# A change to a kernel

A Trainium2 kernel in raw Bass. Each change is traced through the code before it is run; then its result is given, and at the end why.

## The inputs

From the reference program:

~~~python
kernel_name = 'mk_xattn_ffn_d1_seqx_r8_f5a9f1'
~~~

The reference program's inputs, by name, type and shape:

~~~text
x: float32 [16, 256, 128]
ctx_1024: float32 [16, 64, 128]
L0_xattn_Wk: float32 [128, 128]
L0_xattn_Wv: float32 [128, 128]
L0_xattn_bv: float32 [128]
L0_xattn_Wq: float32 [128, 128]
L0_xattn_bq: float32 [128]
L0_xattn_Wo: float32 [128, 128]
L0_xattn_bo: float32 [128]
L0_ffn_Wr: float32 [128, 8]
L0_ffn_br: float32 [8]
L0_ffn_W1: float32 [8, 128, 512]
L0_ffn_b1: float32 [8, 512]
L0_ffn_g1: float32 [8, 512]
L0_ffn_be1: float32 [8, 512]
L0_ffn_W2: float32 [8, 512, 128]
L0_ffn_b2: float32 [8, 128]
L0_ffn_g2: float32 [8, 128]
L0_ffn_be2: float32 [8, 128]
~~~

## The kernel

This version passes the check below. Parts that the changes do not touch are left out, as marked.

~~~python
import concourse.bass as bass
import numpy as np
from concourse import mybir
from contextlib import ExitStack
F32, F16, BF16, U32, I32 = (mybir.dt.float32, mybir.dt.float16, mybir.dt.bfloat16, mybir.dt.uint32,
                            mybir.dt.int32)
ALU = mybir.AluOpType
ACT = mybir.ActivationFunctionType
AX = mybir.AxisListType
class Count:
    def __init__(self, sem):
        self.sem, self.n = sem, 0
    def up(self, ins):
        ins.then_inc(self.sem, 1)
        self.n += 1
def build(nc, A, out):
    P = 128
    B, S, D = A["x"].shape
    KEYS = A["ctx_1024"].shape[1]
    TOKENS = B * S
    TILES = TOKENS // P
    E, _, F = A["L0_ffn_W1"].shape
    K = 2
    FC = F // P
    GT = 4
    GROUPS = TILES // GT
    EPS = 1e-5
    SCALE = float(D) ** -0.5
    CTX_TILES = B * KEYS // P
# ... lines 30 to 39 left out
    FIRST = 2 * GT
    assert GT * P == 2 * S and 2 * KEYS == P
    ctx = ExitStack()
    with ctx:
        def sb(name, shape, dt=F32):
            return ctx.enter_context(nc.sbuf_tensor(name, shape, dt))
        def signal(name):
# ... lines 47 to 52 stand in the diff
        ctx_in = A["ctx_1024"].rearrange("b s d -> (b s) d").rearrange("(i p) d -> p i d", p=P)
        ans_v = answers[TRASH:, :].rearrange("(k p i) d -> p k i d", k=K, p=P)
        ones = sb("ones", [P, P])
        ones16 = sb("ones16", [P, P], F16)
        twos = sb("twos", [P, P])
# ... lines 58 to 64 stand in the diff
        onesb = sb("onesb", [P, P], BF16)
        iota_e = sb("iota_e", [P, GT, E])
        zero_rows = sb("zero_rows", [P, E + SPARE, ROW], F16)
# ... lines 68 to 77 left out
        woT = sb("woT", [P, D + E])
        wkq = sb("wkq", [P, D])
        wkq_st = sb("wkq_st", [P, 6])
        wkq_mv = sb("wkq_mv", [P, 2])
        wvo = sb("wvo", [P, D + E])
        bcol = sb("bcol", [P, 3])
        kb_col = sb("kb_col", [P, TILES])
# ... lines 85 to 90 stand in the diff
        sdT = [sb(f"sdT{n}", [c, P]) for n, c in enumerate((FIRST, TILES - FIRST))]
        rl = [kq[:, n * F // 2:(n + 1) * F // 2].bitcast(F16).rearrange("p (c n) -> p c n", c=FC) for n in range(2)]
        vo = sb("vo", [P, CTX_TILES, D + E])
        wr = sb("wr", [P, E])
        brow = sb("brow", [P, E])
        w1f = sb("w1f", [P, E * F])
        w2f = sb("w2f", [P, E * FC, D])
        w1h, w1l, w2h, w2l = ([sb(f"{name}_{c}", [P, E * P], F16) for c in range(FC)]
                              for name in ("w1h", "w1l", "w2h", "w2l"))
        w1_last = [t[:, :].bitcast(F32) for t in w2h + w2l]
        w2_mean = sb("w2_mean", [P, E * D])
# ... lines 102 to 107 left out
        w2_rows = sb("w2_rows", [2, E * D])
        c2 = sb("c2", [P, E * D])
        g2 = sb("g2", [P, E * D])
# ... lines 111 to 123 stand in the diff
        apart, apart2, within = (sb(name, [P, TILES]) for name in ("apart", "apart2", "within"))
        st = sb("st", [P, GT, 6])
        mv = sb("mv", [P, GT, 2])
# ... lines 127 to 193 left out
        w2_flat = w2f[:, :, :].rearrange("p c d -> p (c d)")
        HG = GROUPS // 2
        ya = [part_c(w1f if g < HG else w2_flat, g % HG, K) for g in range(GROUPS)]
        res = [t[:, :].bitcast(F32).rearrange("p (i d) -> p i d", i=GT) for t in w1h + w1l]
        H = E // 2
# ... lines 199 to 201 left out
        def flat(name):
            return A[name].rearrange("e f -> (e f)")
# ... lines 204 to 209 left out
        def unit(t, n):
            return t[n % FC][:, n // FC * H * P:(n // FC + 1) * H * P].rearrange("p (e f) -> p e f", e=H)
        def unit_in(t, n):
            return t.rearrange("p (e c f) -> p e c f", e=E, c=FC)[:, n // FC * H:(n // FC + 1) * H, n % FC, :]
# ... lines 214 to 234 left out
        def half(t, h):
            return t[:, h * H * D:(h + 1) * H * D]
# ... lines 237 to 244 left out
        base = bank[5][:, 64:64 + GT * E]
# ... lines 246 to 249 left out
        ld_wkq, ld_wv, ld_wo, ld_bq, ld_bvo, ld_br, ld_b1, ld_gb, ld_b2, ld_g2, ld_be2 = (
# ... lines 251 to 255 left out
        ld_w2 = [signal(f"ld_w2_{h}") for h in range(2)]
        s_ones, s_ident, s_zeros, s_const = (signal(n) for n in (
# ... lines 258 to 267 left out
        def from_act(eng, step):
            eng.wait_ge(c_setup, ACT_SETUP.index(step) + 1)
# ... lines 270 to 278 left out
        s_copy = [signal(f"pay_copy{n}") for n in range(2)]
        s_sc = [signal(f"scatter{n}") for n in range(2)]
        q_stat, q_root1, q_root2, q_max, q_sum, q_top, q_pos, q_scale, q_tab, q_gate = (signal(n) for n in (
            "chain_stat", "chain_root1", "chain_root2", "chain_max", "chain_sum", "chain_top", "chain_pos",
            "chain_scale", "chain_tables", "chain_gate"))
        s_gexp = signal("gate_exp")
        s_gate = signal("gates")
        s_diag, s_share, p_share, s_shareT, p_be2, s_be2 = (signal(n) for n in (
# ... lines 287 to 294 stand in the diff
        p_xsT, s_xsT, p_h, s_rh, s_rl, p_y, s_sum, s_s2, s_vv, s_std1, s_u, s_ur, s_st2, s_ag2, s_std2, s_w, \
            s_rs, s_z = (signal(n) for n in (
                "pe_xsT", "xsT", "pe_h", "r_hi", "r_lo", "pe_y", "sum", "square_diag", "var1", "std1",
                "affine", "relu2", "stats2", "aggr2", "std2", "gained", "rstd", "z"))
        s_row = [signal(f"rows{n}") for n in range(NX)]
        s_ans = [signal(f"answer{n}") for n in range(NZ)]
        s_ya = [signal(f"back{g}") for g in range(GROUPS)]
        s_first, q_res, s_res = signal("first_scaled"), signal("chain_combine"), signal("combined")
        s_out = signal("stored")
        def scattered(n):
# ... lines 305 to 317 stand in the diff
        def column(eng, reg, j, width):
            drop = BITS * (j % PACK) + (F // width).bit_length() - 1
            return eng.snap((reg >> drop) & ((E - 1) * width), min_val=0, max_val=(E - 1) * width)
        @block.sync
        def sync(eng):
            for h in range(2):
                tiles = slice(h * CTX_TILES // 2, (h + 1) * CTX_TILES // 2)
                eng.dma_start(cx[:, tiles, :], ctx_in[:, tiles, :]).then_inc(ld_ctx[h], 16)
            eng.dma_start(bcol[:, 0:1], A["L0_xattn_bq"].rearrange("(p o) -> p o", o=1)).then_inc(ld_bq, 16)
# ... lines 327 to 331 left out
            eng.dma_start(gb[0:NB, :], flat("L0_ffn_g1").rearrange("(c p) -> c p", p=P)).then_inc(ld_gb, 16)
            eng.dma_start(gb[NB:2 * NB, :], flat("L0_ffn_be1").rearrange("(c p) -> c p", p=P)).then_inc(ld_gb, 16)
            for h in range(2):
                eng.dma_start(w1f[:, h * H * F:(h + 1) * H * F].rearrange("p (e f) -> p e f", e=H),
                              A["L0_ffn_W1"][h * H:(h + 1) * H].rearrange("e d f -> d e f")).then_inc(ld_w1[h], 16)
                for e_ in range(h * H, (h + 1) * H):
# ... lines 338 to 349 stand in the diff
            for h in range(2):
                eng.wait_ge(ld_w1[h], 16 * (1 + H))
            eng.dma_start(w1f[D - 1:D, :], flat("L0_ffn_b1").rearrange("(o n) -> o n", o=1)).then_inc(ld_b1, 16)
            eng.wait_ge(s_const, 1)
# ... lines 354 to 361 stand in the diff
                eng.dma_start(slots[bass.ds(row, P), :], zero_rows[:, e_, :]).then_inc(s_zero, 16)
            eng.wait_ge(s_tab, 1)
# ... lines 364 to 377 left out
        def gpsimd(eng):
            eng.memset(ones[:, :], 1.0).then_inc(s_ones, 1)
            eng.wait_ge(s_ones, 1)
            eng.affine_select(out=ident[:, :], in_=ones[:, :], compare_op=ALU.is_equal, fill=0.0, base=0,
                              pattern=[[-1, P]], channel_multiplier=1).then_inc(s_ident, 1)
            eng.memset(ones16[:, :], 1.0)
            eng.memset(onesb[:, :], 1.0)
# ... lines 385 to 392 stand in the diff
                eng.memset(pay[n][:, 0, :, D - 1:D], 1.0)
                eng.memset(pay[n][:, 0, :, 2 * D - 1:2 * D], 0.0)
            for n in range(4):
                eng.memset(sd[n][:, :], 1.0)
            for n in range(3):
                eng.memset(rh[n][:, 0:2], 1.0)
                eng.memset(rh[n][:, 2:].rearrange("p (c n) -> p c n", c=FC)[:, :, P:], 1.0)
            eng.iota(iota_e[:, :, :], [[0, GT], [1, E]], base=0, channel_multiplier=0,
# ... lines 401 to 409 left out
            eng.memset(twos[:, :], 2.0).then_inc(s_ones, 1)
            eng.wait_ge(s_ones, 3)
            eng.affine_select(out=ident16[:, :], in_=ones16[:, :], compare_op=ALU.is_equal, fill=0.0, base=0,
                              pattern=[[-1, P]], channel_multiplier=1)
            for n in range(2):
                eng.affine_select(out=square_mask[n][:, 0:P], in_=ones[:, :], compare_op=ALU.is_equal, fill=0.0,
                                  base=0, pattern=[[-1, P]], channel_multiplier=1)
                eng.affine_select(out=square_mask[n][:, P + 1:], in_=twos[:, :], compare_op=ALU.is_equal, fill=0.0,
                                  base=0, pattern=[[-1, P]], channel_multiplier=1)
            eng.wait_ge(s_zeros, 1)
            eng.iota(zero_rows[:, :, 2 * D:].bitcast(U32)[:, :, 0], [[P, E + SPARE]], base=0, channel_multiplier=1)
            eng.affine_select(out=below[:, :], in_=onesb[:, :], compare_op=ALU.is_gt, fill=0.0, base=0,
                              pattern=[[1, P]], channel_multiplier=-1)
            eng.affine_select(out=not_below[:, :], in_=onesb[:, :], compare_op=ALU.is_ge, fill=0.0, base=0,
                              pattern=[[-1, P]], channel_multiplier=1)
            eng.affine_select(out=tri[:, :, :], in_=ones[0:1, 0:E * E].rearrange("p (a b) -> p a b", a=E),
                              compare_op=ALU.is_ge, fill=0.0, base=0, pattern=[[1, E], [-1, E]],
                              channel_multiplier=0).then_inc(s_const, 1)
            for n in range(2):
                c, first = (FIRST, 0) if n == 0 else (TILES - FIRST, FIRST)
                from_act(eng, f"key_bias{n}")
                for b in range(c // 2):
                    of_tile = kb[0:c, first // 2 + b:first // 2 + b + 1, :].to_broadcast([c, 2, KEYS])
                    t = eng.affine_select(out=kb_tile[n][:, 2 * b:2 * b + 2, :], in_=of_tile, compare_op=ALU.is_equal,
                                          fill=0.0, base=-2 * b, pattern=[[-1, 2], [0, KEYS]], channel_multiplier=1)
# ... lines 435 to 462 left out
        def tensor(eng):
            def mm(dst, lhsT, rhs, start=True, stop=True):
                return eng.matmul(dst, lhsT, rhs, start=start, stop=stop)
# ... lines 466 to 473 left out
            def keys(h):
                from_act(eng, "vb" if h else "ctxT0")
                to = bank[7 if h else 4][:, :]
# ... lines 477 to 481 left out
            def sd_rows(n):
                eng.wait_ge(s_sd, n + 1)
                tiles = slice(0, FIRST) if n == 0 else slice(FIRST, TILES)
                if n == 0:
                    from_act(eng, "ctxT0")
                c = tiles.stop - tiles.start
                ends(p_setup, PE_SETUP, f"sdT{n}", done,
# ... lines 489 to 498 stand in the diff
                           n == tiles[-1])
                ends(p_setup, PE_SETUP, f"values{v}", done, t)
# ... lines 501 to 543 left out
            def base_start():
                eng.wait_ge(s_const, 1)
                from_act(eng, "key_bias1")
                mm_beside(base, ones[0:1, :], as_row(region0[0:1, :], GT), True)
            def ranks(g):
                m = mask[g % 2]
                eng.wait_ge(s_mask, g + 1)
                mm_beside(base, below[:, :], m[:, :])
                for d in range(1, GT):
                    t = mm_beside(base[:, d * E:], onesb[:, :], m[:, 0:(GT - d) * E])
                t.then_inc(p_rank, 1)
            def base_next(g):
                m = mask[g % 2]
                eng.wait_ge(s_pos, g + 1)
                mm_beside(base, not_below[:, :], m[:, :])
                for d in range(1, GT):
                    t = mm_beside(base[:, 0:(GT - d) * E], onesb[:, :], m[:, d * E:])
                t.then_inc(p_base, 1)
            def gains():
                eng.wait_ge(ld_gb, 32)
                from_act(eng, "values0")
                ends(p_setup, PE_SETUP, "gains", done,
                     eng.transpose(bank[6][:, 0:2 * NB], gb[:, :], ident[0:2 * NB, 0:2 * NB]))
# ... lines 567 to 573 stand in the diff
                if part == 0:
# ... lines 575 to 581 stand in the diff
                    t = mm(bank[6 + h][0:2, at_d:at_d + D], gm[:, n, :], w2f[:, n, :], False,
# ... lines 583 to 596 stand in the diff
            ends(p_setup, PE_SETUP, "wkq", done, mm(bank[0][:, 0:D], WK, WQ))
            eng.wait_ge(s_ident, 1)
            ctxT(0)
            eng.wait_ge(ld_bq, 16)
            ends(p_setup, PE_SETUP, "key_col", done,
                 mm(bank[1][:, 0:TILES], WK, bcol[:, 0:1].to_broadcast([P, TILES])))
# ... lines 603 to 631 left out
            gains()
            base_start()
# ... lines 634 to 655 stand in the diff
                if n > 2:
                    base_next(n - 2)
                    ranks(n - 1)
                if n < GROUPS - 2:
# ... lines 660 to 679 stand in the diff
            def turn(j):
                eng.wait_ge(s_row[j % NX], 16 * (j // NX + 1))
                if j >= 2:
                    eng.wait_ge(s_xsT, j - 1)
                to = psX[j % 2][:, 0:P].bitcast(F16)
                for n in range(2):
                    t = eng.transpose(to[:, n * P:(n + 1) * P], xs[j % NX][:, n * D:(n + 1) * D], ident16[:, :])
                t.then_inc(p_xsT, 1)
            def up(j):
                addresses(j)
                hi, lo = xsT[j % 2][:, 0:P], xsT[j % 2][:, P:2 * P]
                eng.wait_ge(s_xsT, j + 1)
                if j >= 3:
                    eng.wait_ge(s_rl, j - 2)
                for c in range(FC):
                    dst = psH[j % 3][:, c * P:(c + 1) * P]
                    wh, wl = (chunk(t, j, c) for t in (w1h, w1l))
                    mm(dst, wh, hi, True, False)
                    mm(dst, wh, lo, False, False)
                    t = mm(dst, wl, hi, False, True)
                t.then_inc(p_h, 1)
# ... lines 701 to 742 left out
            for g in range(GROUPS):
                to = psX[g // HG][0:GT * E, g % HG * P:(g % HG + 1) * P]
# ... lines 745 to 751 left out
            for g in range(GROUPS):
# ... lines 753 to 756 left out
                mm(bank[2 + g % 6][:, :], shareT[:, g * P:(g + 1) * P], be2_diag[:, :]).then_inc(p_be2, 1)
        @block.scalar
        def scalar(eng):
            def copy(dst, src):
                return eng.activation(dst, src, ACT.Copy)
# ... lines 762 to 773 left out
                setup(f"sdT{n}", sdT[n][:, :], bank[2][0:sdT[n].shape[0], 256:256 + P])
            def values(v):
# ... lines 776 to 782 stand in the diff
            def root1_guess(n):
                tiles = slice(0, FIRST) if n == 0 else slice(FIRST, TILES)
                eng.wait_ge(s_var1, n + 1)
                root_guess(ve1[:, tiles], y1[:, tiles], s_guess1)
# ... lines 787 to 789 left out
            def xT_copy(g):
# ... lines 791 to 793 left out
                copy(xT[g % 2][:, :], bank[0][:, :]).then_inc(s_xT, 1)
            def probs(g):
# ... lines 796 to 798 left out
                for i in range(GT):
                    n, to = g * GT + i, by_place(i)
                    t = eng.activation(ex[:, to, :], bank[1][:, i * KEYS:(i + 1) * KEYS], ACT.Exp, bias=nmax[:, i:i + 1],
                                       scale=rstd1[:, n:n + 1], accum_out=psum_[:, to:to + 1])
                t.then_inc(s_prob, 1)
            def pT_copy(g):
                eng.wait_ge(p_pT, g + 1)
                if g >= 1:
                    eng.wait_ge(p_attn, g)
                copy(pT[:, :, :], bank[2][:, 0:2 * P].rearrange("p (q k) -> p q k", q=2)).then_inc(s_pT, 1)
# ... lines 809 to 814 left out
            def xt_(g):
# ... lines 816 to 819 left out
                for i in range(GT):
                    t = eng.activation(xt[:, i, :], x2[:, g * GT + i, 0:D], ACT.Identity, bias=nmr2[:, i:i + 1],
                                       scale=rstd2[:, i:i + 1])
                t.then_inc(s_xt, 1)
            def pay_hi(g):
# ... lines 825 to 827 left out
                if g == 0:
                    eng.wait_ge(s_const, 1)
                copy(pay[g % 2][:, 0, :, 0:D - 1], xt[:, :, 0:D - 1]).then_inc(s_hi, 1)
                copy(pay[g % 2][:, :, :, 2 * D:2 * D + 2].bitcast(U32)[:, :, :, 0],
                     home_row[:, :, g * GT:(g + 1) * GT]).then_inc(s_home, 1)
            def square_sum(col, src, room, c):
                eng.activation(room[c][:, :].rearrange("p (e f) -> p e f", e=E), of_chunk(src, c), ACT.Square,
                               accum_out=ss[:, col * FC + c:col * FC + c + 1]).then_inc(s_ss, 1)
            def w_down(n):
                eng.wait_ge(s_w2c, (n // FC + 1) * H)
                eng.activation(unit(w2h, n), unit_in(w2_flat, n), ACT.Copy, scale=sc[:, 1:2]).then_inc(s_w2h, 1)
            def w_up(n):
                eng.activation(unit(w1h, n), unit_in(w1f[:, :], n), ACT.Copy, scale=sc[:, 0:1]).then_inc(s_w1h, 1)
# ... lines 841 to 852 stand in the diff
            eng.dma_start(WO, A["L0_xattn_Wo"]).then_inc(ld_wo, 16)
            eng.dma_start(WV, A["L0_xattn_Wv"]).then_inc(ld_wv, 16)
            eng.dma_start(bcol[:, 1:2], A["L0_xattn_bv"].rearrange("(p o) -> p o", o=1)).then_inc(ld_bvo, 16)
            eng.dma_start(bcol[:, 2:3], A["L0_xattn_bo"].rearrange("(p o) -> p o", o=1)).then_inc(ld_bvo, 16)
            eng.dma_start(brow[:, :], row1("L0_ffn_br").to_broadcast([P, E])).then_inc(ld_br, 16)
            eng.wait_ge(s_ones, 2)
            eng.activation(gs[0:1, 0:1], ones[0:1, 0:1], ACT.Exp).then_inc(c_exp, 1)
# ... lines 860 to 877 left out
            for n in range(1, GROUPS + 1):
# ... lines 879 to 881 left out
                    probs(n)
                if n > 2:
# ... lines 884 to 889 stand in the diff
                    xT_copy(n + 1)
# ... lines 891 to 908 stand in the diff
                    square_sum(1, w2_flat, w1h, c)
                if n == min(UP_SQUARES):
                    eng.wait_ge(ld_b1, 16)
# ... lines 912 to 925 stand in the diff
            def turn_copy(j):
                eng.wait_ge(p_xsT, j + 1)
                if j >= 2:
                    eng.wait_ge(p_h, j - 1)
                copy(xsT[j % 2][:, :], psX[j % 2][:, 0:P].bitcast(F16)).then_inc(s_xsT, 1)
# ... lines 931 to 953 left out
            def std2(j):
# ... lines 955 to 957 left out
                eng.activation(sd2(j), mv2[j % 4][:, 1:2], ACT.Sqrt, bias=epsS[:, 1:2]).then_inc(s_std2, 1)
            def scaled(j):
# ... lines 960 to 962 left out
                eng.activation(z[j % NZ], w_[j % 3], ACT.Copy, scale=rs2(j)).then_inc(s_z, 1)
# ... lines 964 to 970 left out
            for p in range(SLOT_TILES + LAG2):
# ... lines 972 to 985 left out
                if p == SLOT_TILES + 1:
                    for h in range(2):
                        eng.wait_ge(p_share, h + 1)
                        eng.wait_ge(s_zero, 16 * (E + 1))
                        copy(shareT[:, h * HG * P:(h + 1) * HG * P], psX[h][0:GT * E, :]).then_inc(s_shareT, 1)
# ... lines 991 to 1001 left out
        def vector(eng):
            stat, root1, root2, smx, sums, tops, poss, scl, tabs, gat = (Count(q) for q in (
                q_stat, q_root1, q_root2, q_max, q_sum, q_top, q_pos, q_scale, q_tab, q_gate))
            def wkq_centred():
                wkq_ = Count(q_wkq)
                from_pe(eng, "wr_mean")
                eng.scalar_tensor_tensor(out=ident_wr[:, D:], in0=bank[6][:, 256:256 + E], scalar=-1.0 / D, in1=wr[:, :],
                                         op0=ALU.mult, op1=ALU.add).then_inc(c_wrc, 1)
# ... lines 1010 to 1030 left out
            def var1_(n):
                tiles = slice(0, FIRST) if n == 0 else slice(FIRST, TILES)
# ... lines 1033 to 1040 left out
                eng.scalar_tensor_tensor(out=ve1[:, tiles], in0=within[:, tiles], scalar=1.0 / D, in1=apart2[:, tiles],
                                         op0=ALU.mult, op1=ALU.add).then_inc(s_var1, 1)
            def root1_(n):
                tiles = slice(0, FIRST) if n == 0 else slice(FIRST, TILES)
# ... lines 1045 to 1052 left out
                eng.tensor_tensor(dev1[:, tiles], v, r, ALU.mult).then_inc(s_sd, 1)
                root1.up(eng.tensor_scalar(nrstd1[:, tiles], r, -1.0, None, ALU.mult))
            def max_(g):
# ... lines 1056 to 1062 left out
                eng.tensor_tensor(nmax[:, :], smax[:, :], nrstd1[:, g * GT:(g + 1) * GT], ALU.mult).then_inc(s_smax, 1)
            def normed(g):
                eng.wait_ge(s_prob, g + 1)
                sums.up(eng.reciprocal(rsum[:, :], psum_[:, :]))
                if g >= 1:
                    eng.wait_ge(p_pT, g)
                eng.wait_ge(q_sum, sums.n)
                eng.tensor_tensor(prob[:, :, :], ex[:, :, :], per_key(rsum[:, :]), ALU.mult).then_inc(s_norm, 1)
            def stats2(g):
# ... lines 1072 to 1082 left out
                eng.tensor_scalar(ve2[:, :], mv[:, :, 1], EPS, None, ALU.add).then_inc(s_var, 1)
# ... lines 1084 to 1105 left out
            def pay_lo(g):
                p = pay[g % 2]
                if g == 0:
                    eng.wait_ge(s_const, 1)
# ... lines 1110 to 1144 left out
            def gains():
                from_pe(eng, "gains")
                scl.up(eng.tensor_copy(gbT[:, :], bank[6][:, 0:2 * NB]))
                eng.tensor_scalar(gm[:, :, 0], bank[6][:, 0:NB], 1.0 / F, None, ALU.mult)
                eng.tensor_copy(gm[:, :, 1], bank[6][:, NB:2 * NB]).then_inc(s_gm, 1)
                eng.wait_ge(q_scale, scl.n)
                scl.up(eng.tensor_reduce(gmax[:, :], g1c[:, :], AX.X, ALU.max, apply_absolute_value=True))
                eng.wait_ge(q_scale, scl.n)
# ... lines 1153 to 1179 stand in the diff
                eng.tensor_tensor(cols(w1f, e_)[0:D - 1, :], cols(w1f, e_)[0:D - 1, :], w1_last[e_][0:D - 1, :],
                                  ALU.subtract).then_inc(s_w1x, 1)
            def w_centred(e_):
# ... lines 1183 to 1189 stand in the diff
                                                 in1=w2_mean[:, e_ * D:(e_ + 1) * D], op0=ALU.mult, op1=ALU.subtract)
                t.then_inc(s_w2c, 1)
            def w_down_lo(n):
                eng.wait_ge(s_w2h, n + 1)
                eng.scalar_tensor_tensor(out=unit(w2l, n), in0=unit_in(w2_flat, n), scalar=sc[:, 1:2], in1=unit(w2h, n),
                                         op0=ALU.mult, op1=ALU.subtract).then_inc(s_w2l, 1)
            def w_up_lo(n):
                eng.wait_ge(s_w1h, n + 1)
                eng.scalar_tensor_tensor(out=unit(w1l, n), in0=unit_in(w1f[:, :], n), scalar=sc[:, 0:1], in1=unit(w1h, n),
                                         op0=ALU.mult, op1=ALU.subtract).then_inc(s_w1l, 1)
            def tables():
                end = base[0:1, 0:E]
# ... lines 1202 to 1237 stand in the diff
                tabs.up(eng.tensor_scalar(sb_[:, :], sx[:, :], float(REGION), None, ALU.mult))
                eng.wait_ge(q_tab, tabs.n)
                eng.tensor_copy(packed[:, :], packf[:, :])
                tabs.up(eng.scalar_tensor_tensor(out=sa[:, :], in0=sa[:, :], scalar=float(P), in1=sb_[:, :],
                                                 op0=ALU.mult, op1=ALU.add))
# ... lines 1243 to 1247 left out
            def gates():
# ... lines 1249 to 1253 left out
                eng.tensor_tensor(gate[:, 1, :], ge_[:, :], gate[:, 0, :], ALU.mult).then_inc(s_gate, 1)
            def shares_():
                eng.wait_ge(s_gate, 1)
                for k in range(K):
                    by_expert = gate[:, k, :].rearrange("p (g i a) -> p g i a", g=GROUPS, a=1)
                    t = eng.tensor_tensor(shares[:, k, :, :, :], oh[:, :, k, :, :],
                                          by_expert.to_broadcast([P, GROUPS, GT, E]), ALU.mult)
                gat.up(t)
                eng.wait_ge(q_gate, gat.n)
# ... lines 1263 to 1274 stand in the diff
            var1_(0)
            root1_(0)
            stats1(2)
# ... lines 1278 to 1280 left out
            normed(0)
# ... lines 1282 to 1285 left out
            eng.wait_ge(s_const, 1)
            for n in range(1, GROUPS + 1):
                if 2 < n < GROUPS:
                    max_(n)
                stats2(n - 1)
# ... lines 1291 to 1313 stand in the diff
                weights(n, 3)
                if n == 1:
# ... lines 1316 to 1321 stand in the diff
            regs = [pack_reg(eng, q) for q in range(PACKS)]
            off = {}
            def r_lo(j):
# ... lines 1325 to 1327 left out
                eng.scalar_tensor_tensor(out=rl[j % 2][:, :, :], in0=psH[j % 3][:, :].rearrange("p (c n) -> p c n", c=FC),
                                         scalar=0.0, in1=rh_all(j), op0=ALU.max, op1=ALU.subtract).then_inc(s_rl, 1)
            def square_sums(j):
# ... lines 1331 to 1333 left out
                eng.tensor_tensor_reduce(squares[:, :], psY[j % 3][:, D:D + 2 * P + 1], square_mask[j % 2][:, :], 1.0, 0.0,
                                         ALU.mult, ALU.add, s2[j % 4][:, :]).then_inc(s_s2, 1)
# ... lines 1336 to 1339 left out
            def affine(j):
# ... lines 1341 to 1343 left out
                eng.scalar_tensor_tensor(out=u[j % 3], in0=psY[j % 3][:, 0:D], scalar=rs1(j),
                                         in1=c2[:, bass.ds(off[j], D)], op0=ALU.mult, op1=ALU.add).then_inc(s_u, 1)
# ... lines 1346 to 1353 left out
            def gained(j):
# ... lines 1355 to 1357 left out
                eng.scalar_tensor_tensor(out=w_[j % 3], in0=ur[j % 3], scalar=mv2[j % 4][:, 0:1],
                                         in1=g2[:, bass.ds(off[j], D)], op0=ALU.subtract, op1=ALU.mult).then_inc(s_w, 1)
# ... lines 1360 to 1416 left out
~~~

## The check

Each version is built for the chip and then run in the instruction-level simulator with its race detector on. The run must end, and the outputs must be finite and agree with the reference within bounds. A version can fail by a data race, a semaphore race, a deadlock, NaN or inf, wrong values, a read of memory that it has not written, or a refusal by the build. The simulator fills memory that was never written with NaN and refuses most reads of bytes that still belong to an earlier tile. The race detector takes semaphore waits and drains, with what follows from them, as order. Queue order serves between TensorE's matmuls and transposes, except in the row-tile case below; on another engine it does not order a compute instruction's write after an earlier compute instruction's read, whatever the distance. It also counts as data races, when nothing orders them, two engines on one PSUM bank and 32-partition quadrant, reads included; two matmuls from different row tiles of one tiling mode into one bank and quadrant; and two Pool instructions in which different Q7 cores both read or both write the same 16 partitions, the cores being counted from each operand's start partition. A wait on an engine's compute instruction covers its earlier compute instructions. Most reads of SBUF or PSUM bytes last written under another tensor's name are refused, padding included.

## Change 1, to the kernel above

~~~diff
--- before.py
+++ after.py
@@ -47,6 +47,7 @@
             return ctx.enter_context(nc.semaphore(name))
         bank = [ctx.enter_context(nc.psum_tensor(f"bank{i}", [P, 512], F32)) for i in range(8)]
         slots = nc.dram_tensor("slot_rows", (E * REGION + SPARE * P, ROW), F16).ap()
+        w2_sums = nc.dram_tensor("w2_sums", (2, E * D), F32).ap()
         answers = nc.dram_tensor("answers", (TRASH + K * TOKENS, D), F32).ap()
         x_in = A["x"].rearrange("b (p q) d -> p b (q d)", q=2)
         out_v = out.rearrange("b (p q) d -> p b q d", q=2)
@@ -58,7 +59,6 @@
         ident_wr = sb("ident_wr", [P, D + E])
         ident = ident_wr[:, 0:P]
         ident16 = sb("ident16", [P, P], F16)
-        pick_row = sb("pick_row", [2, 2, P])
         second = sb("second", [1, 2])
         below = sb("below", [P, P], BF16)
         not_below = sb("not_below", [P, P], BF16)
@@ -85,6 +85,8 @@
         vb_row = sb("vb_row", [1, D + E])
         kq = sb("kq", [P, CTX_TILES * P])
         kb = sb("kb", [TILES, B, KEYS])
+        ident_sc = [wkq[:, :], woT[:, 0:P]]
+        minus16 = twos[:, 0:P // 2].bitcast(F16)
         kb_room = sb("kb_room", [P, (TILES - FIRST) * KEYS])
         kb_tile = [sb("kb_tile0", [FIRST, FIRST, KEYS]),
                    kb_room[0:TILES - FIRST, :].rearrange("p (i k) -> p i k", k=KEYS)]
@@ -111,13 +113,11 @@
         be2_diag = sb("be2_diag", [GT * E, GT * D])
         ss = sb("ss", [P, 2 * FC + 1])
         gmax = sb("gmax", [P, 1])
-        total = sb("total", [P, 2 * FC + 1])
         bound = sb("bound", [P, 2])
         top_exp = sb("top_exp", [P, 2])
         half_exp = sb("half_exp", [P, 2], U32)
         sc_exp = sb("sc_exp", [P, 2], U32)
         sc = sb("sc", [P, 2])
-        sc2 = sb("sc2", [P, 2])
         squared = sb("squared", [P, 2])
         epsS = sb("epsS", [P, 2])
         st1a = sb("st1a", [P, TILES, 6])
@@ -287,8 +287,9 @@
             "be2_diag", "shares", "pe_shares", "sharesT", "pe_offsets", "offsets"))
         s_gm, s_ss, s_ss3, p_tot, s_tot, s_scale, s_w1x = (signal(n) for n in (
             "gains", "square_sums", "gain_square", "pe_totals", "totals", "scale", "w1_less_last"))
-        p_rows, s_rows_, p_mean, s_mean, p_off, s_c2 = (signal(n) for n in (
-            "pe_w2_rows", "w2_rows", "pe_w2_mean", "w2_mean", "pe_offset", "c2"))
+        p_rows, s_rows_, st_sums, ld_off, s_c2, p_low, s_low = (signal(n) for n in (
+            "pe_w2_rows", "w2_rows", "w2_sums", "ld_offset", "c2", "pe_low", "low_copied"))
+        ld_mean = [signal(f"ld_mean{h}") for h in range(2)]
         s_w2c, s_w2h, s_w2l, s_w1h, s_w1l = (signal(n) for n in (
             "w2_centred", "w2_hi", "w2_lo", "w1_hi", "w1_lo"))
         s_tail, s_tab, s_zero = signal("tails"), signal("tables"), signal("zeroed")
@@ -305,13 +306,15 @@
             return 16 * K * GT * (n // 2 + 1)
         def answered(j):
             return 16 * (j // NZ + 1)
-        LESS_LAST = {2: (0, 1, 2, 3), 3: (4, 5, 6, 7)}
-        CENTRE = {4: (None, None, None, 0), 5: (1, 2, None, 3), 6: (None, None, 4, 5), 7: (6, None, 7, None)}
-        UP_LO = {6: (0, None, None, None), 7: (None, 1, None, 2), 8: (3, 4, 5, 6)}
+        NONE = ((),) * 4
+        LESS_LAST = {2: ((0,), (), (), (1, 2, 3, 4)), 3: ((), (), (), (5, 6, 7))}
+        CENTRE = {4: ((), (), (), (0,)), 5: ((), (1,), (2,), (3,)), 6: ((), (), (4,), (5,)), 7: ((6,), (), (7,), ())}
+        UP_LO = {7: ((), (3,), (), ()), 8: ((4,), (5,), (), ())}
         DOWN_SQUARES = {2: (0, 1), 3: (2, 3)}
         UP_SQUARES = {3: (0,), 4: (1, 2, 3)}
-        UP_HI = {5: (0,), 6: (1, 2, 3, 4, 5), 7: (6, 7)}
-        DOWN_HI = {7: (0, 1, 2), 8: (3, 4, 5, 6, 7)}
+        UP_HI = {5: (0, 1, 2), 6: (3, 4, 5, 6), 7: (7,)}
+        DOWN_HI = {7: (0, 1), 8: (2, 3, 4, 5, 6, 7)}
+        UP_BY_PE, DOWN_BY_PE = 3, 6
         block = ctx.enter_context(nc.Block())
         def pack_reg(eng, q):
             return eng.value_load(packed[0:1, q:q + 1], min_val=0, max_val=F * ((1 << (BITS * PACK)) - 1))
@@ -338,12 +341,6 @@
                     eng.dma_start(w1_last[e_], A["L0_ffn_W1"][e_, D - 1:D, :].to_broadcast([P, F])
                                   ).then_inc(ld_w1[h], 16)
             eng.dma_start(b2row[:, :], flat("L0_ffn_b2").rearrange("(o n) -> o n", o=1)).then_inc(ld_b2, 16)
-            for h in range(2):
-                eng.dma_start(w2f[:, h * H * FC:(h + 1) * H * FC, :],
-                              A["L0_ffn_W2"][h * H:(h + 1) * H].rearrange("e (c p) d -> p (e c) d", p=P)
-                              ).then_inc(ld_w2[h], 16)
-            eng.dma_start(g2[:, :], flat("L0_ffn_g2").rearrange("(o n) -> o n", o=1).to_broadcast([P, E * D])
-                          ).then_inc(ld_g2, 16)
             eng.wait_ge(s_diag, 1)
             for i in range(GT):
                 eng.dma_start(be2_diag[i * E:(i + 1) * E, i * D:(i + 1) * D], A["L0_ffn_be2"]).then_inc(ld_be2, 16)
@@ -354,8 +351,25 @@
             eng.dma_start(slots[E * REGION:, :].rearrange("(n p) r -> p n r", p=P), zero_rows[:, E:, :]
                           ).then_inc(s_zero, 16)
             for g in range(GROUPS):
+                if g in (3, 5):
+                    h = g // 4
+                    eng.wait_ge(s_rows_, h + 1)
+                    eng.dma_start(half(w2_sums, h), half(w2_rows, h)).then_inc(st_sums, 16)
+                    eng.wait_ge(st_sums, 16 * (h + 1))
+                    eng.dma_start(half(w2_mean, h), half(w2_sums[0:1, :], h).to_broadcast([P, H * D])
+                                  ).then_inc(ld_mean[h], 16)
                 eng.wait_ge(s_lo, g + 1)
                 eng.dma_start(pay[g % 2][:, 1, :, 0:2 * D], pay[g % 2][:, 0, :, 0:2 * D]).then_inc(s_copy[g % 2], 16)
+                if g in (3, 5):
+                    eng.dma_start(half(c2, h), half(w2_sums[1:2, :], h).to_broadcast([P, H * D])).then_inc(ld_off, 16)
+                if g > 0:
+                    continue
+                for h in range(2):
+                    eng.dma_start(w2f[:, h * H * FC:(h + 1) * H * FC, :],
+                                  A["L0_ffn_W2"][h * H:(h + 1) * H].rearrange("e (c p) d -> p (e c) d", p=P)
+                                  ).then_inc(ld_w2[h], 16)
+                eng.dma_start(g2[:, :], flat("L0_ffn_g2").rearrange("(o n) -> o n", o=1).to_broadcast([P, E * D])
+                              ).then_inc(ld_g2, 16)
             eng.wait_ge(s_tail, 1)
             for e_ in range(E):
                 row = eng.value_load(tail[0:1, e_:e_ + 1], min_val=e_ * REGION, max_val=e_ * REGION + TOKENS)
@@ -385,8 +399,6 @@
             eng.memset(guess0[:, :], 0.5 * LN2 * (BIAS - 0.043)).then_inc(s_ones, 1)
             for n in range(2):
                 eng.memset(second[:, n:n + 1], float(n))
-                eng.affine_select(out=pick_row[:, n, :], in_=ones[0:2, :], compare_op=ALU.is_equal, fill=0.0,
-                                  base=-n, pattern=[[0, P]], channel_multiplier=1)
             eng.memset(be2_diag[:, :], 0.0).then_inc(s_diag, 1)
             eng.memset(zero_rows[:, :, :], 0.0).then_inc(s_zeros, 1)
             for n in range(2):
@@ -489,10 +501,10 @@
                      eng.transpose(bank[2][0:c, 256:256 + P], dev1[:, tiles], ident[:, :]))
             def values(v):
                 tiles = range(3 * v, min(3 * v + 3, CTX_TILES))
-                from_act(eng, ("vb", "keys1", "values0")[v])
+                from_act(eng, ("vb", "keys1", "values1")[v])
                 if v == 2:
-                    eng.wait_ge(s_gm, 1)
-                to = bank[6 + v % 2][:, 0:len(tiles) * (D + E)]
+                    eng.wait_ge(s_tot, 1)
+                to = bank[7 if v == 1 else 6][:, 0:len(tiles) * (D + E)]
                 mm(to, ones[0:1, :], repeat(vb_row[:, :], len(tiles)), stop=False)
                 for c, n in enumerate(tiles):
                     t = mm(to[:, c * (D + E):(c + 1) * (D + E)], cxT[:, n * P:(n + 1) * P], wvo[:, :], False,
@@ -567,7 +579,7 @@
             def totals():
                 eng.wait_ge(s_ss, 2 * FC)
                 eng.wait_ge(s_ss3, 1)
-                eng.wait_ge(s_mean, 1)
+                eng.wait_ge(s_rows_, 1)
                 mm(bank[6][:, 0:2 * FC + 1], ones[:, :], ss[:, :]).then_inc(p_tot, 1)
             def w_rows(h, part):
                 first = h * H * FC
@@ -575,7 +587,8 @@
                     eng.wait_ge(ld_b2, 16)
                     eng.wait_ge(s_gm, 1)
                     eng.wait_ge(ld_w2[h], 16)
-                    from_act(eng, "values2")
+                    if h:
+                        from_act(eng, "values1")
                     mm(bank[6 + h][0:2, :], second[:, :], half(b2row, h), stop=False)
                 for n in range(first + part * H * FC // 2, first + (part + 1) * H * FC // 2):
                     at_d = (n // FC) % H * D
@@ -583,14 +596,24 @@
                            n % (H * FC) == H * FC - 1)
                 if part:
                     t.then_inc(p_rows, 1)
-            def w_mean(h):
-                eng.wait_ge(s_rows_, h + 1)
-                mm(bank[6 + h][:, :], pick_row[:, 0, :], half(w2_rows, h)).then_inc(p_mean, 1)
-            def w_offset(h):
-                if h == 0:
-                    eng.wait_ge(s_tot, 1)
-                eng.wait_ge(s_mean, h + 1)
-                mm(bank[6 + h][:, :], pick_row[:, 1, :], half(w2_rows, h)).then_inc(p_off, 1)
+            def low_to(k):
+                if k == 0:
+                    from_act(eng, "values2")
+                elif k == 1:
+                    eng.wait_ge(s_rows_, 2)
+                else:
+                    eng.wait_ge(s_low, k - 1)
+                return bank[6 + k % 2][:, :]
+            def up_low(n):
+                to = low_to(n)
+                eng.wait_ge(s_w1h, n + 1)
+                mm(to, ident_sc[0], unit_in(w1f[:, :], n), stop=False)
+                mm(to, minus16, unit(w1h, n), False).then_inc(p_low, 1)
+            def down_low(n):
+                to = low_to(UP_BY_PE + n)
+                eng.wait_ge(s_w2h, n + 1)
+                mm(to, ident_sc[1], unit_in(w2_flat, n), stop=False)
+                mm(to, minus16, unit(w2h, n), False).then_inc(p_low, 1)
             eng.wait_ge(s_ones, 1)
             eng.wait_ge(ld_wkq, 48)
             ends(p_setup, PE_SETUP, "wr_mean", done, mm(bank[6][:, 256:256 + E], ones[:, :], wr[:, :]))
@@ -634,22 +657,19 @@
             xT_(2)
             skip(1)
             for n in range(1, GROUPS + 1):
-                if n == 2:
-                    base_next(0)
-                if n <= 2:
-                    ranks(n - 1)
+                if n == 1:
+                    ranks(0)
                 if n < GROUPS:
                     probT(n)
-                    if n == 3:
-                        from_act(eng, "values2")
+                    if n in (3, 6):
+                        from_act(eng, f"values{n // 3}")
                     attend(n)
                 if n == 1:
                     sd_rows(1)
                     from_act(eng, "keys1")
-                if n in (4, 6):
-                    w_mean(n // 5)
-                if n == 5:
-                    totals()
+                if n == 2:
+                    base_next(0)
+                    ranks(1)
                 if n < GROUPS - 1:
                     score_bias(n + 1)
                     score_of(n + 1, range(GT))
@@ -660,20 +680,30 @@
                     xT_(n + 2)
                 if n < GROUPS - 1:
                     skip(n + 1)
-                if n == 1:
+                if n == 2:
                     values(1)
+                if n == 3:
+                    w_rows(0, 0)
+                    w_rows(0, 1)
+                if n == 4:
+                    totals()
+                    w_rows(1, 0)
+                if n == 5:
+                    w_rows(1, 1)
                     values(2)
-                if n in (2, 3):
-                    w_rows(0, n - 2)
-                if n in (4, 5):
-                    w_rows(1, n - 4)
-                if n in (6, 7):
-                    w_offset(n - 6)
+                if n == 6:
+                    up_low(0)
+                if n == 7:
+                    up_low(1)
+                    up_low(2)
             base_next(GROUPS - 1)
+            for n in range(DOWN_BY_PE):
+                down_low(n)
             eng.wait_ge(s_gate, 1)
             eng.wait_ge(s_tab, 1)
-            eng.wait_ge(s_w1l, E)
-            eng.wait_ge(s_w2l, E)
+            eng.wait_ge(s_low, UP_BY_PE + DOWN_BY_PE)
+            eng.wait_ge(s_w1l, E - UP_BY_PE)
+            eng.wait_ge(s_w2l, E - DOWN_BY_PE)
             eng.wait_ge(s_c2, 2)
             regs = [pack_reg(eng, q) for q in range(PACKS)]
             off = {}
@@ -776,7 +806,7 @@
                 tiles = slice(3 * v, min(3 * v + 3, CTX_TILES))
                 n = tiles.stop - tiles.start
                 setup(f"values{v}", vo[:, tiles, :],
-                      bank[6 + v % 2][:, 0:n * (D + E)].rearrange("p (c d) -> p c d", c=n))
+                      bank[7 if v == 1 else 6][:, 0:n * (D + E)].rearrange("p (c d) -> p c d", c=n))
             def root_guess(v, y_, sem):
                 eng.activation(y_, v.bitcast(U32), ACT.Exp, bias=guess0[:, 0:1], scale=-0.5 * LN2 / (1 << MANTISSA)
                                ).then_inc(sem, 1)
@@ -841,12 +871,21 @@
             def w_rows_copy(h):
                 eng.wait_ge(p_rows, h + 1)
                 copy(half(w2_rows, h), bank[6 + h][0:2, :]).then_inc(s_rows_, 1)
-            def w_mean_copy(h):
-                eng.wait_ge(p_mean, h + 1)
-                copy(half(w2_mean, h), bank[6 + h][:, :]).then_inc(s_mean, 1)
-            def c2_copy(h):
-                eng.wait_ge(p_off, h + 1)
-                eng.activation(half(c2, h), bank[6 + h][:, :], ACT.Copy, scale=sc[:, 1:2]).then_inc(s_c2, 1)
+            def c2_scaled():
+                eng.wait_ge(ld_off, 32)
+                eng.activation(c2[:, :], c2[:, :], ACT.Copy, scale=sc[:, 1:2]).then_inc(s_c2, 1)
+            def scaled_ident():
+                eng.wait_ge(s_const, 1)
+                for n in range(2):
+                    eng.activation(ident_sc[n], ident[:, :], ACT.Copy, scale=sc[:, n:n + 1])
+                eng.activation(minus16, ident16[:, :], ACT.Copy, scale=-1.0)
+            def low_copy(k, dst):
+                eng.wait_ge(p_low, k + 1)
+                copy(dst, bank[6 + k % 2][:, :].rearrange("p (e f) -> p e f", e=H)).then_inc(s_low, 1)
+            def w_up_low(n):
+                low_copy(n, unit(w1l, n))
+            def w_down_low(n):
+                low_copy(UP_BY_PE + n, unit(w2l, n))
             eng.dma_start(WK, A["L0_xattn_Wk"]).then_inc(ld_wkq, 16)
             eng.dma_start(WQ, A["L0_xattn_Wq"]).then_inc(ld_wkq, 16)
             eng.dma_start(wr[:, :], A["L0_ffn_Wr"]).then_inc(ld_wkq, 16)
@@ -884,6 +923,8 @@
                     root2_guess(n - 1)
                 if n == 1:
                     keys(1)
+                if n in (3, 6):
+                    values(n // 3)
                 if n in (4, 6):
                     w_rows_copy(n // 5)
                 if n < GROUPS - 1:
@@ -891,18 +932,16 @@
                 if 2 < n < GROUPS:
                     pT_copy(n)
                 xt_(n - 1)
+                if n == 2:
+                    pT_copy(2)
                 pay_hi(n - 1)
-                if n <= 2:
-                    pT_copy(n)
-                if n in (4, 6):
-                    w_mean_copy(n // 5)
+                if n == 1:
+                    pT_copy(1)
                 if n < GROUPS:
                     x2_copy(n)
                 if n == 1:
                     sd_rows(1)
                 if n == 2:
-                    values(1)
-                    values(2)
                     eng.wait_ge(ld_w2[0], 16)
                     eng.wait_ge(ld_w2[1], 16)
                 for c in DOWN_SQUARES.get(n, ()):
@@ -912,14 +951,21 @@
                     eng.wait_ge(s_w1x, E)
                 for c in UP_SQUARES.get(n, ()):
                     square_sum(0, w1f[:, :], w1l, c)
-                if n in (7, 8):
-                    c2_copy(n - 7)
                 if n == min(UP_HI):
                     eng.wait_ge(s_scale, 1)
+                    scaled_ident()
+                if n == 7:
+                    w_up_low(0)
+                    c2_scaled()
+                if n == 8:
+                    w_up_low(1)
+                    w_up_low(2)
                 for e_ in UP_HI.get(n, ()):
                     w_up(e_)
                 for e_ in DOWN_HI.get(n, ()):
                     w_down(e_)
+            for n in range(DOWN_BY_PE):
+                w_down_low(n)
             eng.wait_ge(q_gate, 1)
             eng.activation(ge_[:, :], gd[:, :], ACT.Exp).then_inc(s_gexp, 1)
             eng.activation(gs[:, 0:1], ones[:, 0:1], ACT.Sqrt).then_inc(s_gexp, 1)
@@ -1153,27 +1199,22 @@
                 eng.tensor_tensor(ss[:, 2 * FC:2 * FC + 1], gmax[:, :], gmax[:, :], ALU.mult).then_inc(s_ss3, 1)
             def weight_scale():
                 eng.wait_ge(p_tot, 1)
-                eng.tensor_copy(total[:, :], bank[6][:, 0:2 * FC + 1]).then_inc(s_tot, 1)
-                eng.wait_ge(s_tot, 1)
-                scl.up(eng.tensor_reduce(squared[:, :], total[:, 0:2 * FC].rearrange("p (n c) -> p n c", c=FC), AX.X,
+                scl.up(eng.tensor_reduce(squared[:, :], bank[6][:, 0:2 * FC].rearrange("p (n c) -> p n c", c=FC), AX.X,
                                          ALU.add))
                 eng.wait_ge(q_scale, scl.n)
-                eng.tensor_copy(bound[:, 0:1], squared[:, 0:1])
-                scl.up(eng.tensor_tensor(bound[:, 1:2], squared[:, 1:2], total[:, 2 * FC:2 * FC + 1], ALU.mult))
+                scl.up(eng.tensor_tensor(squared[:, 1:2], squared[:, 1:2], bank[6][:, 2 * FC:2 * FC + 1], ALU.mult))
                 eng.wait_ge(q_scale, scl.n)
-                scl.up(eng.tensor_scalar(bound[:, :], bound[:, :], 1e-24, 1e36, ALU.max, ALU.min))
-                eng.wait_ge(q_scale, scl.n)
+                eng.tensor_scalar(bound[:, :], squared[:, :], 1e-24, 1e36, ALU.max, ALU.min).then_inc(s_tot, 1)
+                eng.wait_ge(s_tot, 1)
                 scl.up(eng.tensor_scalar(half_exp[:, :], bound[:, :].bitcast(U32), MANTISSA + 1, None,
                                          ALU.logical_shift_right))
                 eng.wait_ge(q_scale, scl.n)
-                eng.wait_ge(s_const, 1)
                 scl.up(eng.tensor_tensor(sc_exp[:, :], top_exp[:, :], half_exp[:, :], ALU.subtract))
                 eng.wait_ge(q_scale, scl.n)
                 scl.up(eng.tensor_scalar(sc[:, :].bitcast(U32), sc_exp[:, :], MANTISSA, None, ALU.logical_shift_left))
                 eng.wait_ge(q_scale, scl.n)
-                scl.up(eng.tensor_tensor(sc2[:, :], sc[:, :], sc[:, :], ALU.mult))
-                eng.wait_ge(q_scale, scl.n)
-                eng.tensor_scalar(epsS[:, :], sc2[:, :], EPS, None, ALU.mult).then_inc(s_scale, 1)
+                eng.scalar_tensor_tensor(out=epsS[:, :], in0=sc[:, :], scalar=EPS, in1=sc[:, :], op0=ALU.mult, op1=ALU.mult
+                                         ).then_inc(s_scale, 1)
             def w_less_last(e_):
                 if e_ % H == 0:
                     eng.wait_ge(ld_w1[e_ // H], 16 * (1 + H))
@@ -1183,7 +1224,7 @@
                 eng.wait_ge(q_scale, 1)
                 eng.wait_ge(s_ss, FC)
                 eng.wait_ge(p_rows, e_ // H + 1)
-                eng.wait_ge(s_mean, e_ // H + 1)
+                eng.wait_ge(ld_mean[e_ // H], 16)
                 for c in range(FC):
                     n = e_ * FC + c
                     t = eng.scalar_tensor_tensor(out=w2f[:, n, :], in0=w2f[:, n, :], scalar=g1c[:, n:n + 1],
@@ -1202,36 +1243,29 @@
                 eng.wait_ge(p_base, GROUPS)
                 eng.tensor_copy(tail[:, :], end).then_inc(s_tail, 1)
                 tabs.up(eng.tensor_tensor(cnt[:, :], end, region0[0:1, :], ALU.subtract))
-                w_up_lo(7)
                 eng.wait_ge(q_tab, tabs.n)
                 tabs.up(eng.tensor_scalar(cnti[:, :], cnt[:, :], float(P - 1), None, ALU.add))
-                w_down_lo(0)
+                w_up_lo(6)
                 eng.wait_ge(q_tab, tabs.n)
                 tabs.up(eng.tensor_scalar(nti[:, :], cnti[:, :], P.bit_length() - 1, None, ALU.arith_shift_right))
-                w_down_lo(1)
                 eng.wait_ge(q_tab, tabs.n)
                 tabs.up(eng.tensor_copy(ntf[:, :], nti[:, :]))
-                w_down_lo(2)
                 eng.wait_ge(q_tab, tabs.n)
                 tabs.up(eng.tensor_tensor(ntri[:, :, :], tri[:, :, :], as_row(ntf[:, :], E), ALU.mult))
-                w_down_lo(3)
                 eng.wait_ge(q_tab, tabs.n)
                 tabs.up(eng.tensor_reduce(cum[:, :], ntri[:, :, :], AX.X, ALU.add))
-                w_down_lo(4)
+                w_up_lo(7)
                 eng.wait_ge(q_tab, tabs.n)
                 tabs.up(eng.tensor_tensor(full[:, :, :], as_row(cum[:, :], N_TAB),
                                           slot_no[:, :].rearrange("p (j a) -> p j a", a=1).to_broadcast([1, N_TAB, E]),
                                           ALU.is_le))
-                w_down_lo(5)
                 eng.wait_ge(q_tab, tabs.n)
                 eng.tensor_reduce(sx[:, :], full[:, :, :], AX.X, ALU.add)
                 tabs.up(eng.tensor_tensor(fulln[:, :, :], full[:, :, :], as_row(ntf[:, :], N_TAB), ALU.mult))
-                w_down_lo(6)
                 eng.wait_ge(q_tab, tabs.n)
                 eng.scalar_tensor_tensor(out=smin[:, :], in0=sx[:, :], scalar=float(E - 1),
                                          in1=digit[:, :, :].rearrange("p a k -> p (a k)"), op0=ALU.min, op1=ALU.mult)
                 tabs.up(eng.tensor_reduce(sfirst[:, :], fulln[:, :, :], AX.X, ALU.add))
-                w_down_lo(7)
                 eng.wait_ge(q_tab, tabs.n)
                 eng.tensor_reduce(packf[:, :], smin[:, :].rearrange("p (a k) -> p a k", k=PACK), AX.X, ALU.add)
                 eng.tensor_tensor(sa[:, :], slot_no[:, :], sfirst[:, :], ALU.subtract)
@@ -1263,12 +1297,12 @@
                 eng.tensor_tensor(shares[:, 0, :, :, :], shares[:, 0, :, :, :], shares[:, 1, :, :, :], ALU.add
                                   ).then_inc(s_share, 1)
             def weights(n, place):
-                if n in LESS_LAST:
-                    w_less_last(LESS_LAST[n][place])
-                if CENTRE.get(n, (None,) * 4)[place] is not None:
-                    w_centred(CENTRE[n][place])
-                if UP_LO.get(n, (None,) * 4)[place] is not None:
-                    w_up_lo(UP_LO[n][place])
+                for e_ in LESS_LAST.get(n, NONE)[place]:
+                    w_less_last(e_)
+                for e_ in CENTRE.get(n, NONE)[place]:
+                    w_centred(e_)
+                for e_ in UP_LO.get(n, NONE)[place]:
+                    w_up_lo(e_)
             wkq_centred()
             stats1(0)
             stats1(1)
@@ -1291,23 +1325,24 @@
                 weights(n, 0)
                 if 2 < n < GROUPS:
                     normed(n)
+                if n == 5:
+                    weight_scale()
                 if n <= 2:
                     max_(n)
                 for k in range(7):
                     root2_(k, n - 1)
                 logits(n - 1)
                 logits_bias(n - 1)
+                if n == 2:
+                    normed(2)
                 top_max(n - 1)
                 weights(n, 1)
                 top_index(n - 1)
                 top_hot(n - 1)
                 top_mask(n - 1)
-                if n <= 2:
-                    normed(n)
                 if n == 1:
+                    normed(1)
                     root1_(1)
-                if n == 5:
-                    weight_scale()
                 pay_lo(n - 1)
                 weights(n, 2)
                 pos_(n - 1)
@@ -1316,6 +1351,8 @@
                     gains()
             tables()
             gate_diff()
+            for n in range(DOWN_BY_PE, E):
+                w_down_lo(n)
             gates()
             shares_()
             eng.wait_ge(ld_g2, 16)
~~~

### Trace

1. Hunks in diff order.
 - DRAM tensor `w2_sums` (2, E*D) added; `pick_row`, `total`, `sc2` removed.
 - `ident_sc` takes over `wkq` and `woT[:, 0:P]`; `minus16` takes over half of `twos`.
 - Semaphores `p_mean`, `s_mean`, `p_off` go; `st_sums`, `ld_off`, `ld_mean[2]`, `p_low`, `s_low` come; `s_c2` stays.
 - Schedule tables become tuples of tuples; `UP_BY_PE, DOWN_BY_PE = 3, 6`.
 - Sync: the W2 and g2 loads move after g = 0; at g = 3 and 5, `w2_rows` goes through DRAM into `w2_mean` and `c2`.
 - GpSimd: the `pick_row` fill goes.
 - PE: values 2 moves to bank 6 and to n = 5; `w_mean`/`w_offset` become `up_low`/`down_low` on banks 6 and 7; the final waits change.
 - ACT: `values`, `pT_copy`, `c2_scaled`, `scaled_ident` and the low copies.
 - DVE: `weight_scale` is shortened, `w_centred` waits on `ld_mean`, `tables` loses most residual work, and `normed`/`weight_scale` move.

2. Sizes. `unit` indexes FC tensors and two halves over eight units, so FC = 4, H = 4, E = 8. The tables reach n = 8, so GROUPS = 8 and TILES = 32. `ident[:, :]` copied into `wkq` needs D = P = 128. A half is 512 fp32, exactly one bank.

3. Does the DRAM round trip order its reads? Sync waits `s_rows_, h + 1`, stores with `.then_inc(st_sums, 16)`, then waits `st_sums, 16 * (h + 1)` before both reads. The second store is issued only after value 16 was met, so 32 means that both landed. The Trainium skill's DMA page asks for exactly such a completion wait. `ld_off` is met only at its full 32 and `ld_mean[h]` has one DMA each. Closed.

4. Does the sync queue cycle with DVE? g = 3 needs `s_rows_` 1, from ACT's `w_rows_copy(0)` at n = 4, whose `p_rows` 1 comes from PE at the end of n = 3. DVE's `w_centred(0)` is at n = 4, place 3, after that. g = 5 needs `s_rows_` 2: PE `w_rows(1, 1)` at n = 5, ACT copy at n = 6; DVE reaches `w_centred(4)` at n = 6, place 2. The W2 load follows `s_lo` 1, made in DVE n = 1, while ACT waits for it at n = 2. No cycle here.

5. Bank 6 in order: gains (read by DVE, `s_gm`), `w_rows(0)` waiting `s_gm`, the copy giving `s_rows_` 1, `totals` waiting for that, DVE reads, then `values(2)` waiting `s_tot`. `s_tot` now sits on the `bound` instruction, which follows both DVE reads of bank 6 and waits for them through `q_scale`. `up_low(0)` then waits for values2. Bank 7: keys1, values1 after `from_act keys1`, `w_rows(1)` after values1, `up_low(1)` after `s_rows_` 2. From k = 2 on, `s_low, k - 1` covers the copy of k - 2. No collision is visible.

6. Are context values ready for `attend`? `GT * P == 2 * S` and `2 * KEYS == P` make group g use context tile g. Values 1 holds tiles 3 to 5 and values 2 holds 6 and 7; PE waits at n = 3 and n = 6. PE issues values1 at n = 2 and values2 at n = 5, and ACT copies at n = 3 and n = 6, in the former relative order. Closed.

7. Could PE and ACT block at totals? PE at the end of n = 4 waits `s_ss` 8; the squares are ACT n = 2 (2), n = 3 (2 + 1), n = 4 (3). ACT n = 4 needs scores(4), probT(4), attend(4) and `p_rows` 1, all issued earlier on PE. DVE n = 5 needs `p_tot` 1, issued at n = 4. Progress holds.

8. The borrowed operands. `scaled_ident` runs at ACT n = 5 after `s_scale`, with `s_const` covering GpSimd's last read of `twos` and the fill of `ident16`. keys(1) used `wkq` and ACT already copied its result. The last printed clue for `woT` is its role ahead of `wvo`; those lines are left out. `up_low` waits `s_w1h, n + 1`, an ACT increment later than `scaled_ident`, so the matrices and `w1h` are written. One fp32 pair and one fp16 pair feed one accumulation group, with start on the first only. Closed on printed lines.

9. Residual counts. PE takes up 0, 1, 2; DVE takes 3 (n = 7), 4 and 5 (n = 8), 6 and 7 in `tables`: five, matching `E - UP_BY_PE` = 5. Down: PE 0 to 5, DVE `range(6, 8)`: two, matching `E - DOWN_BY_PE` = 2. `s_low` gets one copy at ACT n = 7, two at n = 8 and six after the loop: 9, matching 3 + 6.
 The handshakes run: `up_low(0)` at PE n = 6 feeds ACT n = 7; `up_low(2)` needs `s_low` 1 from there; `down_low(0)` is k = 3 and needs `s_low` 2 from ACT n = 8. `s_w2h` reaches 2 at n = 7 and 8 at n = 8, before the six down copies. No cycle.

10. `weight_scale`: the reduce reads bank 6 into `squared`, then a wait, then one PSUM input multiplied with one SBUF input, then a wait, then clamping. The dropped `s_const` wait is covered by DVE's `eng.wait_ge(s_const, 1)` ahead of the loop. `epsS` is sc * EPS * sc. Legal and ordered.

11. Is every increment of `s_c2` kept? Before, `c2_copy(h)` carried `.then_inc(s_c2, 1)` and ran for n in (7, 8), giving 2. Now `c2_scaled` holds one activation over all of `c2[:, :]` with `.then_inc(s_c2, 1)`, and it is called once, under `if n == 7`. The total is 1. PE's block before `regs` still has the context line `eng.wait_ge(s_c2, 2)`; the hunk changed the `s_w1l` and `s_w2l` waits just above and left this one. The two DMAs into `c2` increment `ld_off`, not `s_c2`. No printed line raises `s_c2` otherwise; a left-out one cannot be ruled out, but the old two copies already accounted for the whole 2.

12. Consequence: PE passes `s_low` 9, `s_w1l` 5 and `s_w2l` 2, then waits for `s_c2` to go from 1 to 2. It never reaches `turn(j)` or `up(j)`, so `p_xsT` stays 0. ACT's `turn_copy(0)` waits `p_xsT, 1`, and DVE then waits on `psH` work. No engine left running can add the missing increment.

13. Weighing: the DRAM trip, the bank hand-offs, the residual counts and the new handshakes all close on printed lines. The `s_c2` count is off by one on every schedule and halts PE before the expert phase. The left-out last readers of `woT` and any earlier use of `c2` are only possible faults. The forecast is a hang at PE's wait for `s_c2` 2.

Verdict before the run: it deadlocks (chance of passing: 4 in 100).

### Result

The version deadlocked.

~~~text
DeadlockException: Deadlock detected!
simulate(): machine quiescent with 16 timeline(s) still parked — deadlock:
  Core 0: PE is stuck at I-2536 (TensorLoad, kernel.py:320): c2 (Sem192) is 1 and must be >= 2. Everything found on this core that adds to
~~~

## Trying a fix

Step 11 found this fault. The message has PE stuck at `TensorLoad`, with `c2 (Sem192)` at 1 and needing 2: the one increment of `c2_scaled` against PE's `eng.wait_ge(s_c2, 2)` ahead of `pack_reg`. The message is cut after "adds to". The repair lowers the count to 1, since one activation writes both halves.

~~~diff
--- before.py
+++ after.py
@@ -705,5 +705,5 @@
             eng.wait_ge(s_w1l, E - UP_BY_PE)
             eng.wait_ge(s_w2l, E - DOWN_BY_PE)
-            eng.wait_ge(s_c2, 2)
+            eng.wait_ge(s_c2, 1)
             regs = [pack_reg(eng, q) for q in range(PACKS)]
             off = {}
~~~

The single increment comes from the activation over all of `c2[:, :]`, itself behind `ld_off` 32, so count 1 still covers both halves before PE starts the expert matmuls. The other counts on PE's gate match: `s_low` 9, `s_w1l` 5, `s_w2l` 2. The run now reaches the expert phase for the first time. A left-out wait for `s_c2` 2, or a left-out reader of `woT`, `wkq` or `twos`, could still fail it; both look unlikely. Chance of passing: 88 in 100.

The patched version passed the check.

The run confirms that count 1 ends the deadlock and that the expert phase passes the check; it was not run on a chip. It also bears out the forecast that no left-out wait or reader fails the run. The patch cures the fault and gives up no part of the change. The other place to mend is `c2_scaled`, split into two half activations with an increment each.

## Why change 1 failed

The rule comes from the code: a wait is met only if the increments reach its threshold. Before the change, `c2_copy(h)` ran for n in (7, 8) and signalled on each run, which met PE's wait.

On a chip the unpatched version would be harmed too: the Trainium skill's page on debugging hangs names unsatisfiable semaphore waits as a cause of hangs.

The trace in hindsight. The trace's forecast was right. Steps 11 and 12 decided it and hold. One item of step 1 is false: values 2 does not move to bank 6, since the old `bank[6 + v % 2]` already gave bank 6 for v = 2; only its place in the loop moves, from n = 1 to n = 5. The verdict does not rest on it. Step 8 rested on left-out lines for the earlier readers of `wkq` and `woT`, and step 7 partly on left-out score code. Step 13 kept `woT` and any earlier use of `c2` as possible faults; the patched version passes, which settles them for the simulator only. Step 11's doubt about a left-out `s_c2` increment is settled by the value in the message.

To carry over. When a change adds, drops or merges signalling instructions, recount the increments of that semaphore and compare them with every remaining wait, including waits on unchanged lines beside edited ones.
